# A change to a kernel

A Trainium2 kernel in Tile for eight cores. Each change is traced through the code before it is run; then its result is given, and at the end why.

## The inputs

From the reference program:

~~~python
kernel_name = 'mk_flamingo_gated_d1_seqx_r2_0164e8'
~~~

The reference program's inputs, by name, type and shape, before any split over the cores:

~~~text
x: bfloat16 [4, 2048, 512]
ctx_768: bfloat16 [4, 77, 384]
g_xattn: bfloat16 [1]
g_ffn: bfloat16 [1]
L0_xattn_Wq: bfloat16 [512, 1024]
L0_xattn_Wk: bfloat16 [384, 1024]
L0_xattn_Wv: bfloat16 [384, 1024]
L0_xattn_Wo: bfloat16 [1024, 512]
L0_xattn_bo: bfloat16 [512]
L0_ffn_W: bfloat16 [8, 512, 512]
L0_ffn_b: bfloat16 [8, 512]
L0_ffn_logits: bfloat16 [8]
L0_ffn_u: bfloat16 [8]
~~~

## The kernel

This version passes the check below.

~~~python
import math
from concourse import bass, mybir
from concourse.libnrt import ArmIdentity
from concourse.masks import make_identity
from concourse.kernels.custom_comms.operand import get_peer_info
ACT = mybir.ActivationFunctionType
ALU = mybir.AluOpType
AX = mybir.AxisListType
ENG = mybir.EngineType
BF = mybir.dt.bfloat16
F32 = mybir.dt.float32
U32 = mybir.dt.uint32
H, DH, J = 16, 64, 77
D, CD, ID = 512, 384, 1024
NT = 8
PW = 2 * J
UW = 8 * J
VS = 128 + PW
EPS = 1e-5
SCALE = 0.125
N_ARMS = 128
XG = (2, 2, 4)
HB = 2 * PW
def input_shard_spec():
    return {
        "x": (("core_a", "core_b"), "hbm", None),
        "ctx_768": (("core_a", "core_b"), None, None),
        "L0_xattn_Wq": (None, "hbm"),
        "L0_xattn_Wk": (None, "hbm"),
        "L0_xattn_Wv": (None, "hbm"),
        "L0_xattn_Wo": ("hbm", None),
    }
def _root_table():
    arms = [ArmIdentity(k, n=N_ARMS) for k in range(N_ARMS)]
    return {(a.node_id_4, a.logical): a.pa for a in arms}
def kernel(tc, ins, outs):
    nc = tc.nc
    ins = {k: (v[:] if len(v.shape) == 1 else v[tuple([slice(None)] * len(v.shape))]) for k, v in ins.items()}
    x, ctx = ins["x"], ins["ctx_768"]
    out = outs[0][:, :, :].flatten_outer_dims()
    xin = x.flatten_outer_dims().rearrange("(t p) d -> p t d", p=128)
    roots = _root_table()
    with (
        tc.sbuf_pool(name="const", bufs=1) as cp,
        tc.sbuf_pool(name="stat", bufs=6) as sp,
        tc.sbuf_pool(name="work", bufs=3) as wp,
        tc.psum_pool(name="psS", bufs=2) as psS,
        tc.psum_pool(name="psT", bufs=2) as psT,
        tc.psum_pool(name="psM", bufs=2) as psM,
        tc.collective(replica_groups=[list(range(8))],
                      shared_outs=[(recv := cp.tile([128, 7, NT, D], BF, name="recv"))[:],
                                   (aoth := cp.tile([128, 4, UW + 2], BF, name="aoth"))[:],
                                   (both := cp.tile([128, 5, D], BF, name="both"))[:]], sems=NT + 3) as cc,
        tc.manual_schedule(engines={ENG.PE, ENG.Activation, ENG.DVE, ENG.Pool}),
    ):
        ys = cp.tile([128, NT, D], BF, name="ys")
        x_t = [cp.tile([128, n, D], BF, name=f"xg{i}") for i, n in enumerate(XG)]
        x_sb = [x_t[i][:, j, :] for i, n in enumerate(XG) for j in range(n)]
        ctx_sb = cp.tile([J, CD], BF, name="ctx")
        wk = cp.tile([128, 3, 512], BF, name="wk")
        wq = [cp.tile([128, 4, 256], BF, name=f"wq{i}") for i in range(2)]
        wv = cp.tile([128, 3, 512], BF, name="wv")
        wo = cp.tile([128, 4, D], BF, name="wo")
        wf = cp.tile([128, 4, D], BF, name="wf")
        wfc = cp.tile([128, 4, D], BF, name="wfc")
        bf_bc = cp.tile([128, D], BF, name="bf_bc")
        bo_sb = cp.tile([1, D], BF, name="bo_sb")
        g_sb = cp.tile([128, 2], BF, name="g_sb")
        lu = cp.tile([1, 2, 8], BF, name="lu")
        def xload(i):
            t0 = sum(XG[:i])
            (nc.scalar if i == 2 else nc.sync).dma_start(x_t[i][:], xin[:, t0:t0 + XG[i], :])
        nc.scalar.dma_start(wk[:], ins["L0_xattn_Wk"].rearrange("(c p) n -> p c n", p=128))
        nc.scalar.preload_act_table_set("natural_log_exp_and_others")
        nc.scalar.dma_start(g_sb[:, 0:1], ins["g_xattn"].partition_broadcast(128))
        nc.scalar.dma_start(g_sb[:, 1:2], ins["g_ffn"].partition_broadcast(128))
        nc.scalar.dma_start(lu[:, 0, :], ins["L0_ffn_logits"].unsqueeze(0))
        nc.scalar.dma_start(lu[:, 1, :], ins["L0_ffn_u"].unsqueeze(0))
        nc.sync.dma_start(ctx_sb[:], ctx[0])
        for i in range(2):
            nc.sync.dma_start(wq[i][:], ins["L0_xattn_Wq"].rearrange("(c p) n -> p c n", p=128)
                              [:, :, i * 256:(i + 1) * 256])
        xload(0)
        nc.sync.dma_start(wv[:], ins["L0_xattn_Wv"].rearrange("(c p) n -> p c n", p=128))
        nc.sync.dma_start(bo_sb[:], ins["L0_xattn_bo"].unsqueeze(0))
        nc.sync.dma_start(wo[:], ins["L0_xattn_Wo"].rearrange("(c p) n -> p c n", p=128))
        xload(1)
        ident = cp.tile([128, 128], BF, name="ident")
        make_identity(nc, ident[:])
        kbd = cp.tile([128, 4, PW], BF, name="kbd")
        vz = cp.tile([128, 4 * VS], BF, name="vz")
        bown = cp.tile([128, 5, D], BF, name="bown")
        aown = cp.tile([128, 4, UW + 2], BF, name="aown")
        nc.gpsimd.memset(aown[:, :, UW:UW + 2], 1.0)
        ab, bb = [aown, aoth], [bown, both]
        wqT = cp.tile([128, 4, D], BF, name="wqT")
        xTs = [cp.tile([128, 4, 128], BF, name=f"xT{t}") for t in range(NT)]
        ctxT = cp.tile([128, 3, J], BF, name="ctxT")
        warm = cp.tile([128, 512], BF, name="warm")
        nc.vector.memset(warm[:].bitcast(U32), 0)
        epsb = cp.tile([128, 1], F32, name="epsb")
        nc.vector.memset(epsb[:], EPS)
        lnsc = cp.tile([128, 1], F32, name="lnsc")
        nc.vector.memset(lnsc[:], math.log(SCALE))
        nmean = cp.tile([128, 128], BF, name="nmean")
        nc.vector.memset(nmean[:], -1.0 / D)
        nc.vector.memset(kbd[:].bitcast(U32), 0)
        nc.vector.memset(vz[:].bitcast(U32), 0)
        NP = 4
        pbuf = []
        for i in range(NP):
            pb = cp.tile([128, 5 * 128], BF, name=f"pb{i}")
            nc.vector.memset(pb[:, UW:], 0.0)
            if i % 2 == 0:
                nc.vector.memset(pb[:, UW:UW + 1], 1.0)
            pbuf.append(pb)
        bsel = cp.tile([1, 128], BF, name="bsel")
        nc.vector.memset(bsel[:], 0.0)
        th = cp.tile([128, 2], F32, name="th")
        def gates(step):
            if step == 0:
                nc.scalar.activation(th[:], g_sb[:], ACT.Exp, scale=2.0)
                nc.gpsimd.tensor_scalar(th[:], th[:], 1.0, None, ALU.add)
            else:
                nc.vector.reciprocal(th[:], th[:])
                nc.gpsimd.tensor_scalar(th[:], th[:], -2.0, 1.0, ALU.mult, ALU.add)
                r = UW - 4 * 128
                nc.gpsimd.tensor_copy(bsel[:, r:r + 1], th[0:1, 0:1])
        sel = cp.tile([1, 64], F32, name="sel")
        lmax, lsum, gum, z, mx = sel[:, 0:1], sel[:, 1:2], sel[:, 8:16], sel[:, 16:24], sel[:, 24:32]
        ex = sel[:, 32:40]
        idx = cp.tile([1, 8], U32, name="idx")
        def expert(step):
            if step == 0:
                nc.vector.tensor_reduce(lmax, lu[:, 0, :], AX.X, ALU.max)
                nc.gpsimd.tensor_tensor(z, lu[:, 0, :], lmax.to_broadcast([1, 8]), ALU.subtract)
            elif step == 1:
                nc.scalar.activation(gum, lu[:, 1, :], ACT.Ln)
                nc.scalar.activation(ex, z, ACT.Exp)
                nc.scalar.activation(gum, gum, ACT.Ln, scale=-1.0)
            elif step == 2:
                nc.vector.tensor_reduce(lsum, ex, AX.X, ALU.add)
            elif step == 3:
                nc.scalar.activation(lsum, lsum, ACT.Ln)
                nc.gpsimd.tensor_tensor(z, z, lsum.to_broadcast([1, 8]), ALU.subtract)
                nc.gpsimd.tensor_tensor(z, z, gum, ALU.subtract)
            else:
                nc.vector.max(mx, z)
                nc.vector.max_index(idx[:], mx, z)
                e = nc.sync.value_load(idx[0:1, 0:1], min_val=0, max_val=7)
                nc.sync.dma_start(
                    wf[:], ins["L0_ffn_W"][bass.ds(e, 1), :, :].rearrange("o (c p) n -> p (o c) n", p=128))
                nc.sync.dma_start(
                    bf_bc[:], ins["L0_ffn_b"][bass.ds(e, 1), :].rearrange("o d -> (o d)").partition_broadcast(128))
        def warm_up(n):
            ps = psM.tile([128, 512], F32, tag="M", name="warm_ps")
            for _ in range(n):
                nc.tensor.matmul(ps[:], warm[:, 0:128], warm[:], start=True, stop=True)
        def stats(src, ag):
            st = sp.tile([128, 6], F32, tag="bst", name="bst")
            nc.vector.bn_stats(st[:], src)
            nc.vector.bn_aggr(ag, st[:])
        sx = cp.tile([128, NT], F32, name="sx")
        sxx = cp.tile([128, NT], F32, name="sxx")
        rs1 = cp.tile([128, NT], F32, name="rs1")
        junk = cp.tile([128, D], BF, name="junk")
        def ln1_sq(t):
            nc.scalar.activation(junk[:], x_sb[t], ACT.Square, accum_out=sxx[:, t:t + 1])
        def ln1_mean(t):
            s1 = sx[:, t:t + 1]
            nc.scalar.activation(s1, s_ps[t, 0][:, 1, HB:HB + 1], ACT.Square, scale=1.0 / D)
            nc.gpsimd.tensor_scalar(s1, s1, -1.0, EPS, ALU.mult, ALU.add)
        def ln1_rstd(t):
            rs = rs1[:, t:t + 1]
            nc.scalar.activation(rs, sxx[:, t:t + 1], ACT.Ln, bias=sx[:, t:t + 1], scale=1.0 / D)
            nc.scalar.activation(rs, rs, ACT.Exp, bias=lnsc[:], scale=-0.5)
        xT_ps = {}
        def xT(t):
            xT_ps[t] = psT.tile([128, 5, 128], BF, tag="T", name="xT_ps")
            for k in range(4):
                nc.tensor.transpose(xT_ps[t][:, k, :], x_sb[t][:, k * 128:(k + 1) * 128], ident[:])
        def xT_copy(t, eng=nc.scalar.copy):
            eng(xTs[t][:], xT_ps[t][:, 0:4, :])
        wm = cp.tile([128, 4], F32, name="wm")
        wm_ps = psS.tile([128, 2, 512], F32, tag="S", name="wm_ps")
        def wq_mean(j):
            for i in (2 * j, 2 * j + 1):
                for k in range(4):
                    nc.tensor.matmul(wm_ps[:, j, i:i + 1], wq[j][:, k, (i % 2) * 128:(i % 2 + 1) * 128],
                                     nmean[:, 0:1], start=k == 0, stop=k == 3)
            nc.vector.tensor_copy(wm[:, 2 * j:2 * j + 2], wm_ps[:, j, 2 * j:2 * j + 2])
        def wq_t(i):
            pool, tag = (psT, "T") if i % 2 else (psM, "M")
            ps = pool.tile([128, 5, 128], BF, tag=tag, name="wT_ps")
            for k in range(4):
                nc.tensor.transpose(ps[:, k, :], wq[i // 2][:, k, (i % 2) * 128:(i % 2 + 1) * 128], ident[:])
            dst, src = wqT[:, i, :].rearrange("p (k r) -> p k r", k=4), ps[:, 0:4, :]
            if i % 2:
                nc.scalar.activation(dst, src, ACT.Identity, bias=wm[:, i:i + 1])
            else:
                nc.vector.tensor_scalar(dst, src, wm[:, i:i + 1], None, ALU.add)
        def afold(c):
            if c == 2:
                ps = [psM.tile([128, 512], F32, tag="M", name="a_ps") for _ in range(2)]
            else:
                a2 = psS.tile([128, 2, 512], F32, tag="S", name="a_ps")
                ps = [a2[:, 0, :], a2[:, 1, :]]
            for i in range(4):
                nc.tensor.matmul(ps[i // 2][:, (i % 2) * PW:(i % 2 + 1) * PW],
                                 wqT[:, i, c * 128:(c + 1) * 128], kbd[:, i, :], start=True, stop=True)
            lo = nc.scalar.copy(aown[:, c, 0:HB], ps[0][:, 0:HB])
            hi = nc.vector.tensor_copy(aown[:, c, HB:UW], ps[1][:, 0:HB])
            tc.declare_no_dep(hi.ins, lo.ins, reason="they use different banks and columns")
        def ctx_t():
            ct = psT.tile([128, 5, 128], BF, tag="T", name="cT_ps")
            for k in range(3):
                nc.tensor.transpose(ct[:, k, :J], ctx_sb[:, k * 128:(k + 1) * 128], ident[:J, :J])
            nc.vector.tensor_copy(ctxT[:], ct[:, 0:3, :J])
        def proj(w):
            ps = psT.tile([128, 320], F32, tag="T", name="kv_ps")
            for i in range(4):
                for k in range(3):
                    nc.tensor.matmul(ps[:, i * J:(i + 1) * J], w[:, k, i * 128:(i + 1) * 128],
                                     ctxT[:, k, :], start=k == 0, stop=k == 2)
            return ps[:, 0:4 * J].rearrange("p (i j) -> p i j", i=4)
        def kproj():
            src = proj(wk)
            lo = nc.scalar.copy(kbd[0:64, :, 0:J], src[0:64])
            hi = nc.vector.tensor_copy(kbd[64:128, :, J:PW], src[64:128])
            tc.declare_no_dep(hi.ins, lo.ins, reason="they use different partitions")
        def vproj():
            src = proj(wv)
            dst = vz[:].rearrange("p (i w) -> p i w", w=VS)
            lo = nc.scalar.mul(dst[0:64, :, 0:J], src[0:64], th[0:64, 0:1])
            hi = nc.vector.tensor_scalar(dst[64:128, :, J:PW], src[64:128], th[64:128, 0:1], None, ALU.mult)
            tc.declare_no_dep(hi.ins, lo.ins, reason="they use different partitions")
        def bfold(c):
            pool, tag = (psT, "T") if c % 2 else (psM, "M")
            ps = pool.tile([128, 512], F32, tag=tag, name="b_ps")
            prs = [i for i in (c - 1, c) if 0 <= i < 4]
            for n, i in enumerate(prs):
                w0 = i * 256 + (c - i) * 128
                nc.tensor.matmul(ps[:], vz[:, w0:w0 + 128], wo[:, i, :],
                                 start=n == 0, stop=n == len(prs) - 1 and c < 4)
            if c == 4:
                nc.tensor.matmul(ps[:], bsel[:], bo_sb[:], start=False, stop=True)
            if c % 2:
                nc.vector.tensor_copy(bown[:, c, :], ps[:])
            else:
                nc.scalar.copy(bown[:, c, :], ps[:])
        def swap(dst, src, sem):
            for arm in tc.SwitchCoreId([ENG.Pool], n=N_ARMS):
                pi = get_peer_info(arm.pa, roots[(arm.node_id_4, arm.logical ^ 1)])
                cc.remote_dma(dst[:], src[:], remote_sem=sem, pid=pi.peer_pid,
                              routing_id=pi.peer_routing_id, dma_engine_mask=pi.peer_dma_mask)
                back = get_peer_info(roots[(arm.node_id_4, arm.logical ^ 1)], arm.pa)
                cc.wait_inc(sem, bin(back.peer_dma_mask).count("1"), acquire=[dst[:]])
        s_ps, pes, sms, pbs, pts, o_ps, x2s, x2Ts, x2ps = {}, {}, {}, {}, {}, {}, {}, {}, {}
        def s_mm(t, u):
            ps = s_ps[t, u] = psS.tile([128, 2, 512], F32, tag="S", name="s_ps")
            for k in range(4):
                for b in range(2):
                    n = HB + 1 if (u, b) == (0, 1) else HB
                    nc.tensor.matmul(ps[:, b, 0:n], xTs[t][:, k, :], ab[u][:, k, b * HB:b * HB + n],
                                     start=k == 0, stop=False, skip_group_check=True)
        nms, p_ps = {}, {}
        def s_max(t, u):
            nm = nms[t, u] = sp.tile([128, 8], BF, tag="nm", name="nm")
            sv = s_ps[t, u][:, :, 0:2 * PW]
            nc.vector.tensor_reduce(nm[:], sv.rearrange("p b (h j) -> p b h j", j=J), AX.X, ALU.max,
                                    negate=True)
        def s_sub(t, u):
            for b in range(2):
                nc.tensor.matmul(s_ps[t, u][:, b, 0:2 * PW], ident[:],
                                 nms[t, u][:, 4 * b:4 * b + 4].unsqueeze(2).to_broadcast([128, 4, J]),
                                 start=False, stop=True, skip_group_check=True)
        diffs = {}
        def s_sub_dve(t, u):
            df = diffs[t, u] = wp.tile([128, UW], F32, tag="df", name="df")
            nc.vector.tensor_tensor(df[:].rearrange("p (b h j) -> p b h j", b=2, j=J),
                                    s_ps[t, u][:, :, 0:2 * PW].rearrange("p b (h j) -> p b h j", j=J),
                                    nms[t, u][:].rearrange("p (b h) -> p b h", b=2).unsqueeze(3)
                                    .to_broadcast([128, 2, 4, J]), ALU.add)
        def s_exp(t, u):
            pe = pes[t, u] = wp.tile([128, UW], BF, tag="pe", name="pe")
            if (t, u) in diffs:
                nc.scalar.activation(pe[:], diffs[t, u][:], ACT.Exp, scale=rs1[:, t:t + 1])
                return
            nc.scalar.activation(pe[:].rearrange("p (b n) -> p b n", b=2), s_ps[t, u][:, :, 0:2 * PW],
                                 ACT.Exp, scale=rs1[:, t:t + 1])
        def s_sum(t, u):
            sm = sms[t, u] = sp.tile([128, 8], F32, tag="sm", name="sm")
            nc.vector.tensor_reduce(sm[:], pes[t, u][:].rearrange("p (h j) -> p h j", j=J), AX.X, ALU.add)
        def s_rec(t, u):
            nc.vector.reciprocal(sms[t, u][:], sms[t, u][:])
        def s_norm(t, u):
            pb = pbs[t, u] = pbuf[2 * (t % 2) + u]
            eng = nc.vector if (t, u) == (NT - 1, 1) else nc.gpsimd
            eng.tensor_tensor(pb[:, 0:UW].rearrange("p (h j) -> p h j", j=J),
                                    pes[t, u][:].rearrange("p (h j) -> p h j", j=J),
                                    sms[t, u][:].unsqueeze(2).to_broadcast([128, 8, J]), ALU.mult)
        def p_t(t, u):
            pt = psT.tile([128, 5, 128], BF, tag="T", name="pT_ps")
            for c in range(5):
                nc.tensor.transpose(pt[:, c, :], pbs[t, u][:, c * 128:(c + 1) * 128], ident[:])
            p_ps[t, u] = pt
        def p_copy(t, u):
            pts[t, u] = wp.tile([128, 5, 128], BF, tag="pts", name="pts")
            nc.scalar.copy(pts[t, u][:], p_ps[t, u][:])
        def out_mm(t, u, cs=range(5)):
            if u == 0:
                if t == NT - 1:
                    o_ps[t] = psS.tile([128, 2, 512], F32, tag="S", name="o7_ps")[:, 0, :]
                else:
                    o_ps[t] = psM.tile([128, 512], F32, tag="M", name="o_ps")
            for c in cs:
                nc.tensor.matmul(o_ps[t][:], pts[t, u][:, c, :], bb[u][:, c, :], start=u == 0 and c == 0,
                                 stop=u == 1 and c == 4)
        r2s, x1bs, f_ps = {}, {}, {}
        def resid(t):
            x2s[t] = wp.tile([128, D], BF, tag="x2", name="x1")
            nc.vector.tensor_tensor(x2s[t][:], o_ps[t][:], x_sb[t], ALU.add)
        ag2 = {}
        def ln2_stats(t):
            ag2[t] = sp.tile([128, 2], F32, tag="bag", name="bag")
            stats(x2s[t][:], ag2[t][:])
        def ln2_rstd(t):
            r = r2s[t] = sp.tile([128, 1], F32, tag="rs", name="rs")
            nc.scalar.activation(r[:], ag2[t][:, 1:2], ACT.Ln, bias=epsb[:])
            nc.scalar.activation(r[:], r[:], ACT.Exp, scale=-0.5)
        def add_bias(t):
            x1bs[t] = wp.tile([128, D], F32, tag="x1b", name="x1b")
            nc.gpsimd.tensor_tensor(x1bs[t][:], x2s[t][:], bf_bc[:], ALU.add)
        def x2_t(t):
            x2ps[t] = psT.tile([128, 5, 128], BF, tag="T", name="x2T_ps")
            for k in range(4):
                nc.tensor.transpose(x2ps[t][:, k, :], x2s[t][:, k * 128:(k + 1) * 128], ident[:])
        def x2_copy(t):
            x2Ts[t] = wp.tile([128, 4, 128], BF, tag="x2T", name="x2T")
            nc.scalar.copy(x2Ts[t][:], x2ps[t][:, 0:4, :])
        def ffn_mm(t):
            f_ps[t] = psM.tile([128, 512], F32, tag="M", name="f_ps")
            for k in range(4):
                nc.tensor.matmul(f_ps[t][:], x2Ts[t][:, k, :], wfc[:, k, :], start=k == 0, stop=k == 3)
        def ffn_add(t):
            nc.vector.scalar_tensor_tensor(ys[:, t, :], f_ps[t][:], r2s[t][:, 0:1], x1bs[t][:], ALU.mult, ALU.add)
        rows = out[1024:, :].rearrange("(s t p) d -> p s t d", s=7, t=NT)
        def send(t):
            groups = [(1, 4, cc.sems[t]), (4, 8, cc.sems[NT])] if t == NT - 1 else [(1, 8, cc.sems[t])]
            for arm in tc.SwitchCoreId([ENG.Pool, ENG.SP], n=N_ARMS):
                r = arm.logical % 8
                root = roots[(arm.node_id_4, arm.logical - r)]
                if r:
                    pi = get_peer_info(arm.pa, root)
                    (sem,) = [g[2] for g in groups if g[0] <= r < g[1]]
                    cc.remote_dma(recv[:, r - 1, t, :], ys[:, t, :], remote_sem=sem,
                                  pid=pi.peer_pid, routing_id=pi.peer_routing_id,
                                  dma_engine_mask=pi.peer_dma_mask)
                else:
                    if t == 0:
                        cc.wait_entry_barrier(synchronizes=[recv[:]])
                    nc.sync.dma_start(out[t * 128:(t + 1) * 128, :], ys[:, t, :])
                    for lo, hi, sem in groups:
                        inc = 0
                        for s in range(lo, hi):
                            src = roots[(arm.node_id_4, arm.logical + s)]
                            inc += bin(get_peer_info(src, arm.pa).peer_dma_mask).count("1")
                        cc.wait_inc(sem, inc, acquire=[recv[:, lo - 1:hi - 1, t, :]])
                    for lo, hi, sem in groups:
                        nc.sync.dma_start(rows[:, lo - 1:hi - 1, t, :], recv[:, lo - 1:hi - 1, t, :])
        warm_up(6)
        ctx_t()
        warm_up(1)
        kproj()
        wq_mean(0)
        wq_t(0)
        wq_t(1)
        wq_mean(1)
        wq_t(2)
        wq_t(3)
        xT(0)
        xT_copy(0, nc.vector.tensor_copy)
        gates(0)
        for c in range(4):
            afold(c)
            if c == 2:
                gates(1)
        swap(aoth, aown, cc.sems[NT + 1])
        vproj()
        s_mm(0, 0)
        ln1_sq(0)
        ln1_mean(0)
        ln1_rstd(0)
        xT(1)
        s_max(0, 0)
        xT_copy(1)
        expert(0)
        bfold(0)
        expert(1)
        bfold(1)
        s_sub(0, 0)
        s_exp(0, 0)
        bfold(2)
        expert(2)
        expert(3)
        xload(2)
        bfold(3)
        bfold(4)
        s_sum(0, 0)
        s_rec(0, 0)
        s_norm(0, 0)
        swap(both, bown, cc.sems[NT + 2])
        expert(4)
        s_mm(0, 1)
        s_max(0, 1)
        ln1_sq(1)
        s_mm(1, 0)
        ln1_mean(1)
        p_t(0, 0)
        p_copy(0, 0)
        xT(2)
        s_sub(0, 1)
        s_exp(0, 1)
        xT_copy(2)
        wmean = cp.tile([128, D], BF, name="wmean")
        def wf_mean():
            ps = psM.tile([128, 512], F32, tag="M", name="wf_ps")
            for k in range(4):
                nc.tensor.matmul(ps[:], nmean[:], wf[:, k, :], start=k == 0, stop=k == 3)
            nc.scalar.copy(wmean[:], ps[:])
        def wf_scale():
            nc.vector.tensor_scalar(wf[:], wf[:], th[:, 1:2], None, ALU.mult)
            nc.vector.tensor_scalar(bf_bc[:], bf_bc[:], th[:, 1:2], None, ALU.mult)
        def wf_center():
            for k in range(4):
                nc.vector.tensor_tensor(wfc[:, k, :], wf[:, k, :], wmean[:], ALU.add)
        def do(f, t, *a):
            if 0 <= t < NT:
                f(t, *a)
        def tail(t):
            x1 = x2s[t] = wp.tile([128, D], BF, tag="x2", name="x1")
            xt = x2Ts[t] = wp.tile([128, 4, 128], BF, tag="x2T", name="x2T")
            for b in range(2):
                cols = slice(b * 256, b * 256 + 256)
                nc.vector.tensor_tensor(x1[:, cols], o_ps[t][:, cols], x_sb[t][:, cols], ALU.add)
                ps = psT.tile([128, 5, 128], BF, tag="T", name="x2T_ps")
                for k in (2 * b, 2 * b + 1):
                    nc.tensor.transpose(ps[:, k, :], x1[:, k * 128:(k + 1) * 128], ident[:])
                nc.scalar.copy(xt[:, 2 * b:2 * b + 2, :], ps[:, 2 * b:2 * b + 2, :])
            add_bias(t)
            ln2_stats(t)
            ln2_rstd(t)
            fs = []
            for b in range(2):
                f = psM.tile([128, 512], F32, tag="M", name="f_ps")
                fs.append(f)
            for k in range(4):
                for b in range(2):
                    nc.tensor.matmul(fs[b][:, 0:256], xt[:, k, :], wfc[:, k, b * 256:b * 256 + 256],
                                     start=k == 0, stop=k == 3)
            for b in range(2):
                cols = slice(b * 256, b * 256 + 256)
                nc.vector.scalar_tensor_tensor(ys[:, t, cols], fs[b][:, 0:256], r2s[t][:, 0:1],
                                               x1bs[t][:, cols], ALU.mult, ALU.add)
            send(t)
        for t in range(NT - 1):
            if t:
                s_mm(t + 1, 0)
                ln1_mean(t + 1)
                resid(t - 1)
            s_sum(t, 1)
            s_rec(t, 1)
            s_norm(t, 1)
            if t:
                add_bias(t - 1)
            s_max(t + 1, 0)
            s_sub_dve(t + 1, 0)
            if t == 0:
                wf_scale()
            do(ln2_stats, t - 1)
            out_mm(t, 0)
            ln1_rstd(t + 1)
            do(x2_t, t - 1)
            do(x2_copy, t - 1)
            s_exp(t + 1, 0)
            do(xT, t + 3)
            s_mm(t + 1, 1)
            s_sum(t + 1, 0)
            s_rec(t + 1, 0)
            s_norm(t + 1, 0)
            p_t(t, 1)
            p_copy(t, 1)
            if t == 0:
                wf_mean()
            do(xT_copy, t + 3)
            do(ln1_sq, t + 2)
            do(ln2_rstd, t - 1)
            do(ffn_mm, t - 1)
            s_max(t + 1, 1)
            last = t == NT - 2
            if not last:
                s_sub_dve(t + 1, 1)
            do(ffn_add, t - 1)
            do(send, t - 1)
            if t == 0:
                wf_center()
            out_mm(t, 1, range(3))
            if last:
                s_sub(t + 1, 1)
            out_mm(t, 1, range(3, 5))
            s_exp(t + 1, 1)
            p_t(t + 1, 0)
            p_copy(t + 1, 0)
        t = NT - 1
        resid(t - 1)
        add_bias(t - 1)
        x2_t(t - 1)
        x2_copy(t - 1)
        out_mm(t, 0)
        s_sum(t, 1)
        s_rec(t, 1)
        s_norm(t, 1)
        p_t(t, 1)
        p_copy(t, 1)
        ln2_stats(t - 1)
        ln2_rstd(t - 1)
        ffn_mm(t - 1)
        ffn_add(t - 1)
        send(t - 1)
        out_mm(t, 1)
        tail(t)
~~~

## The check

Each version is built for the chip and then run in the instruction-level simulator with its race detector on. The run must end, and the outputs must be finite and agree with the reference within bounds. A version can fail by a data race, a semaphore race, a deadlock, NaN or inf, wrong values, a read of memory that it has not written, or a refusal by the build. The simulator fills memory that was never written with NaN and refuses most reads of bytes that still belong to an earlier tile. Tile gives a tile its slot at its first write; tiles of one tag take their slots in the order in which the code first writes them, while other ready work may be reordered; a deadlock over slots is found when the kernel is built.

## Change 1, to the kernel above

~~~diff
--- before.py
+++ after.py
@@ -50,7 +50,7 @@
         tc.collective(replica_groups=[list(range(8))],
                       shared_outs=[(recv := cp.tile([128, 7, NT, D], BF, name="recv"))[:],
                                    (aoth := cp.tile([128, 4, UW + 2], BF, name="aoth"))[:],
-                                   (both := cp.tile([128, 5, D], BF, name="both"))[:]], sems=NT + 3) as cc,
+                                   (both := cp.tile([128, 5, D], BF, name="both"))[:]], sems=NT + 4) as cc,
         tc.manual_schedule(engines={ENG.PE, ENG.Activation, ENG.DVE, ENG.Pool}),
     ):
         ys = cp.tile([128, NT, D], BF, name="ys")
@@ -190,15 +190,19 @@
                                      nmean[:, 0:1], start=k == 0, stop=k == 3)
             nc.vector.tensor_copy(wm[:, 2 * j:2 * j + 2], wm_ps[:, j, 2 * j:2 * j + 2])
         def wq_t(i):
-            pool, tag = (psT, "T") if i % 2 else (psM, "M")
-            ps = pool.tile([128, 5, 128], BF, tag=tag, name="wT_ps")
-            for k in range(4):
-                nc.tensor.transpose(ps[:, k, :], wq[i // 2][:, k, (i % 2) * 128:(i % 2 + 1) * 128], ident[:])
-            dst, src = wqT[:, i, :].rearrange("p (k r) -> p k r", k=4), ps[:, 0:4, :]
-            if i % 2:
-                nc.scalar.activation(dst, src, ACT.Identity, bias=wm[:, i:i + 1])
-            else:
-                nc.vector.tensor_scalar(dst, src, wm[:, i:i + 1], None, ALU.add)
+            dst = wqT[:, i, :].rearrange("p (k r) -> p k r", k=4)
+            for k0, k1 in ((0, 2), (2, 4)) if i == 3 else ((0, 4),):
+                act = i % 2 and k0 == 0
+                pool, tag = (psT, "T") if act else (psM, "M")
+                ps = pool.tile([128, 5, 128], BF, tag=tag, name="wT_ps")
+                for k in range(k0, k1):
+                    nc.tensor.transpose(ps[:, k, :], wq[i // 2][:, k, (i % 2) * 128:(i % 2 + 1) * 128], ident[:])
+                if act:
+                    lo = nc.scalar.activation(dst[:, k0:k1], ps[:, k0:k1], ACT.Identity, bias=wm[:, i:i + 1])
+                else:
+                    hi = nc.vector.tensor_scalar(dst[:, k0:k1], ps[:, k0:k1], wm[:, i:i + 1], None, ALU.add)
+            if i == 3:
+                tc.declare_no_dep(hi.ins, lo.ins, reason="they use different columns")
         def afold(c):
             if c == 2:
                 ps = [psM.tile([128, 512], F32, tag="M", name="a_ps") for _ in range(2)]
@@ -244,7 +248,7 @@
                                  start=n == 0, stop=n == len(prs) - 1 and c < 4)
             if c == 4:
                 nc.tensor.matmul(ps[:], bsel[:], bo_sb[:], start=False, stop=True)
-            if c % 2:
+            if c in (0, 1, 3):
                 nc.vector.tensor_copy(bown[:, c, :], ps[:])
             else:
                 nc.scalar.copy(bown[:, c, :], ps[:])
@@ -310,9 +314,18 @@
         def out_mm(t, u, cs=range(5)):
             if u == 0:
                 if t == NT - 1:
-                    o_ps[t] = psS.tile([128, 2, 512], F32, tag="S", name="o7_ps")[:, 0, :]
+                    o_ps[t] = psS.tile([128, 2, 512], F32, tag="S", name="o7_ps")
                 else:
                     o_ps[t] = psM.tile([128, 512], F32, tag="M", name="o_ps")
+            if t == NT - 1:
+                for b in range(2):
+                    cols = slice(b * 256, b * 256 + 256)
+                    if u == 0:
+                        nc.tensor.matmul(o_ps[t][:, b, 0:256], ident[:], x_sb[t][:, cols], start=True, stop=False)
+                    for c in cs:
+                        nc.tensor.matmul(o_ps[t][:, b, 0:256], pts[t, u][:, c, :], bb[u][:, c, cols], start=False,
+                                         stop=u == 1 and c == 4)
+                return
             for c in cs:
                 nc.tensor.matmul(o_ps[t][:], pts[t, u][:, c, :], bb[u][:, c, :], start=u == 0 and c == 0,
                                  stop=u == 1 and c == 4)
@@ -346,7 +359,7 @@
             nc.vector.scalar_tensor_tensor(ys[:, t, :], f_ps[t][:], r2s[t][:, 0:1], x1bs[t][:], ALU.mult, ALU.add)
         rows = out[1024:, :].rearrange("(s t p) d -> p s t d", s=7, t=NT)
         def send(t):
-            groups = [(1, 4, cc.sems[t]), (4, 8, cc.sems[NT])] if t == NT - 1 else [(1, 8, cc.sems[t])]
+            groups = [(1, 4, cc.sems[t]), (4, 8, cc.sems[t + 2 + t % 2])] if t >= NT - 2 else [(1, 8, cc.sems[t])]
             for arm in tc.SwitchCoreId([ENG.Pool, ENG.SP], n=N_ARMS):
                 r = arm.logical % 8
                 root = roots[(arm.node_id_4, arm.logical - r)]
@@ -396,28 +409,28 @@
         xT_copy(1)
         expert(0)
         bfold(0)
-        expert(1)
         bfold(1)
         s_sub(0, 0)
         s_exp(0, 0)
+        expert(1)
         bfold(2)
-        expert(2)
-        expert(3)
-        xload(2)
-        bfold(3)
-        bfold(4)
         s_sum(0, 0)
         s_rec(0, 0)
         s_norm(0, 0)
-        swap(both, bown, cc.sems[NT + 2])
+        expert(2)
+        expert(3)
+        bfold(3)
+        bfold(4)
+        xload(2)
+        swap(both, bown, cc.sems[NT + 3])
+        s_mm(0, 1)
         expert(4)
-        s_mm(0, 1)
+        p_t(0, 0)
         s_max(0, 1)
+        s_mm(1, 0)
+        p_copy(0, 0)
         ln1_sq(1)
-        s_mm(1, 0)
         ln1_mean(1)
-        p_t(0, 0)
-        p_copy(0, 0)
         xT(2)
         s_sub(0, 1)
         s_exp(0, 1)
@@ -427,13 +440,13 @@
             ps = psM.tile([128, 512], F32, tag="M", name="wf_ps")
             for k in range(4):
                 nc.tensor.matmul(ps[:], nmean[:], wf[:, k, :], start=k == 0, stop=k == 3)
-            nc.scalar.copy(wmean[:], ps[:])
+            nc.scalar.mul(wmean[:], ps[:], th[:, 1:2])
         def wf_scale():
-            nc.vector.tensor_scalar(wf[:], wf[:], th[:, 1:2], None, ALU.mult)
-            nc.vector.tensor_scalar(bf_bc[:], bf_bc[:], th[:, 1:2], None, ALU.mult)
+            nc.vector.tensor_scalar(wfc[:], wf[:], th[:, 1:2], None, ALU.mult)
         def wf_center():
-            for k in range(4):
-                nc.vector.tensor_tensor(wfc[:, k, :], wf[:, k, :], wmean[:], ALU.add)
+            nc.gpsimd.tensor_scalar(bf_bc[:], bf_bc[:], th[:, 1:2], None, ALU.mult)
+            for k in range(4):
+                (nc.gpsimd if k == 3 else nc.vector).tensor_tensor(wfc[:, k, :], wfc[:, k, :], wmean[:], ALU.add)
         def do(f, t, *a):
             if 0 <= t < NT:
                 f(t, *a)
@@ -442,7 +455,12 @@
             xt = x2Ts[t] = wp.tile([128, 4, 128], BF, tag="x2T", name="x2T")
             for b in range(2):
                 cols = slice(b * 256, b * 256 + 256)
-                nc.vector.tensor_tensor(x1[:, cols], o_ps[t][:, cols], x_sb[t][:, cols], ALU.add)
+                if b:
+                    hi = nc.vector.tensor_copy(x1[:, cols], o_ps[t][:, 1, 0:256])
+                    tc.declare_no_dep(hi.ins, lo.ins, reason="they use different columns")
+                else:
+                    lo = nc.scalar.copy(x1[:, cols], o_ps[t][:, 0, 0:256])
+            for b in range(2):
                 ps = psT.tile([128, 5, 128], BF, tag="T", name="x2T_ps")
                 for k in (2 * b, 2 * b + 1):
                     nc.tensor.transpose(ps[:, k, :], x1[:, k * 128:(k + 1) * 128], ident[:])
@@ -521,9 +539,9 @@
         s_rec(t, 1)
         s_norm(t, 1)
         p_t(t, 1)
-        p_copy(t, 1)
         ln2_stats(t - 1)
         ln2_rstd(t - 1)
+        p_copy(t, 1)
         ffn_mm(t - 1)
         ffn_add(t - 1)
         send(t - 1)
~~~

### Trace

1. The hunks in order.
 - `sems=NT + 3` becomes `NT + 4`, so the indices are 0..11.
 - `wq_t(3)` is split into two halves: psT with ScalarE for k 0..1, psM with VectorE for k 2..3, plus `declare_no_dep`.
 - `bfold(0)` evacuates on VectorE.
 - `out_mm(7, ...)` uses both banks of an S tile, with x added through an identity matmul.
 - `send(t)` for t>=6 has two groups, the second on `cc.sems[t + 2 + t % 2]`.
 - The prologue is reordered, and `swap(both)` moves to `sems[NT+3]`.
 - `wf_mean`, `wf_scale` and `wf_center` apply the gate differently.
 - `tail` drops the residual add and copies the two halves on ScalarE and VectorE.
 - `p_copy(7,1)` moves after `ln2_rstd(6)`.

2. Semaphores. For t=6, 6+2+0 = 8 = NT. For t=7, 7+2+1 = 10 = NT+2. `swap(aoth)` uses NT+1 = 9 and `swap(both)` uses NT+3 = 11. Sends 0..7 use 0..7 for the first group. All twelve indices 0..11 are distinct, and `sems=12` covers them. Sender side: `(sem,) = [g[2] for g in groups if g[0] <= r < g[1]]` gives exactly one semaphore for r in 1..7, and the root counts the same ranges (1..3 and 4..7). Was NT+2 left in use by the old swap? No, that line now reads `cc.sems[NT + 3]`. Closed.

3. `wq_t(3)`. Loop precedence: `for k0, k1 in ((0, 2), (2, 4)) if i == 3 else ((0, 4),)` is a conditional expression over the iterable. For i=0, `act = 0 and ...` is 0: psM, VectorE, k 0..3. For i=1, act is True: psT, ScalarE. For i=2, VectorE. For i=3 the first half uses psT on ScalarE and binds `lo`; the second has act False, psM on VectorE, and binds `hi`. Both are local and bound when i==3.
 `dst[:, k0:k1]` is [128,2,128] and `ps[:, k0:k1]` is [128,2,128]. Columns 0..255 and 256..511 of wqT[:,3,:] are disjoint, and the PSUM tiles are distinct, so the removed dependency hides nothing. `wm[:, 3:4]` was written by `wq_mean(1)` earlier; both only read it. The tile [128,5,128] BF is 1280 bytes, within one bank.

4. Slots of M there: warm_ps (6), warm_ps (1), wT(0), wT(2), wT(3b), then a_ps twice in `afold(2)`. wT(3b) waits for wT(0)'s reader, done earlier. T: ctx, kv, wT(1), wT(3a), xT(0), and each reader precedes in code. In `afold(2)`, two M tiles need wT(2) and wT(3b) released; their VectorE readers come earlier. Closed. Does `afold(c)` wait for both halves? Its matmul at i=3 reads `wqT[:, 3, c*128:...]`; c=0,1 depend on `lo`, c=2,3 on `hi`, both tracked writes.

5. `bfold(0)` on VectorE: program order on VectorE now is `s_max(0,0)`, xT copies on ACT, `expert(0)` tensor_reduce, bfold(0), bfold(1). M slot for b_ps(0) follows a_ps; T slot for b_ps(1) follows xT(1). `xT_copy(1)` is issued before. Values unchanged: a [128,512] PSUM to BF copy.

6. The prologue order on each engine under `manual_schedule` of PE, ACT, DVE and Pool.
 PE: bfold(0), bfold(1), s_sub(0,0), bfold(2), bfold(3), bfold(4), s_mm(0,1), p_t(0,0), s_mm(1,0), xT(2), s_sub(0,1).
 ACT: xT_copy(1), s_exp(0,0), the three of expert(1), bfold(2) copy, expert(3) Ln, bfold(4) copy, xload(2) DMA, then p_copy(0,0), ln1_sq(1), ln1_mean(1), s_exp(0,1).
 DVE: bfold(0), bfold(1), s_sum, s_rec, expert(2), bfold(3), expert(4) max, s_max(0,1).
 Pool: expert(0) z, s_norm(0,0), expert(3) two, swap(both).
 - expert(2) reads `ex` from expert(1), which is earlier in code. expert(3) reads lsum. expert(4) reads z. No cycle.
 - Pool: s_norm(0,0) needs s_rec, which needs s_exp(0,0), which needs s_sub(0,0), which needs s_max(0,0). No data wait on expert.

7. S slots: bufs=2, tile [128,2,512] F32 is two banks each, four in all; psT 2 and psM 2 make 8. S tiles in order: wm_ps, a_ps(0), a_ps(1), a_ps(3), s(0,0), s(0,1), s(1,0). s(1,0) needs s(0,0) released: last reader s_exp(0,0), earlier. But `ln1_mean(0)` also reads s_ps[0,0], earlier. s_mm(1,0) comes before p_copy, and its dependence is on s_exp(0,0) and xT_copy(1); both are earlier on ACT. Is `s_ps[1,0]` bank 1 column HB read in `ln1_mean(1)` after s_mm(1,0)? Yes, and ln1_mean(1) comes after. Closed.
 T slots: b_ps(3), p_t(0,0), xT(2). p_t(0,0) takes a slot after b_ps(1)'s reader on DVE; xT(2) takes that of b_ps(3), read by bfold(3) copy. Then xT_copy(2) frees later. No cycle.

8. Does swap(both) on Pool block PE? Pool waits for peer's bown; both cores execute alike. s_mm(0,1) reads aoth only, acquired by the first swap. p_t(0,0) needs s_norm(0,0), on Pool ahead of swap(both). The xload(2) DMA goes on ACT's queue; x_t[2] holds tiles 4..7, first read at xT(4) later. Written before in code. `expert(4)` on SP is after swap; its DMAs are on SP, not waiting on Pool beyond z.

9. `wf` gating. Originally wf was scaled by g, then wmean = -mean of scaled wf, and wfc = wf*g + wmean. Now code order in t=0: `wf_scale()` writes wfc = wf*g; `wf_mean` computes -mean(wf) and multiplies by `th[:, 1:2]`; `wf_center` adds. Values agree up to rounding. th is [128,2] F32, final after gates(1). `nc.scalar.mul(wmean[:], ps[:], th[:, 1:2])` has the form of `nc.scalar.mul(dst..., th[0:64, 0:1])` in vproj.
 bf_bc scaling moved to `wf_center` at the end of trip t=0 on Pool. First reader of bf_bc is `add_bias(t-1)` at t=1, after. bf_bc is read also nowhere else. ScalarE/VectorE/Pool operands are in SBUF; the gpsimd tensor_scalar with a [128,1] F32 scalar is SBUF-only. GpSimd tensor_tensor on wfc[:,3,:] and wmean is SBUF. First read of wfc after `wf_center`: `ffn_mm(0)` at t=1, tracked. Different k rows of wfc do not conflict.
 M slots in t=0: out_mm(0,0) creates o_ps(0), wf_mean creates wf_ps, both M. Then at t=1 out_mm(1,0) takes wf_ps's slot, freed before o_ps(0)'s. Unchanged from before.

10. `out_mm(7,0)`: o7 is an S tile of two banks. For each b: the identity matmul on `x_sb[7][:, cols]`, start=True into bank b columns 0..255, then five chunks with start=False. ident.T @ x equals x: out [128,256]. Then out_mm(7,1) adds with stop at c==4. The Trainium skill's PSUM page says `first_mm` clears the whole 2 KiB bank in the quadrants written, so two groups open in one bank and quadrant that both use `first_mm` would clash. Here b=0 and b=1 lie in different banks: 512 F32 is 2048 bytes, so `[:, b, ...]` starts at bank b. Safe. Operands: pts [128,128] BF by bb [128,256] BF. The rest of the bank is not read.
 cs is `range(5)`, reused in both b loops without exhaustion.

11. S slot of o7: the S order is ..., s(7,0), s(7,1), o7. o7 needs s(7,0)'s slot: readers are s_max, s_sub_dve(7,0), and ln1_mean(7), all before. s_sub_dve is the last at t=6. First write is the identity matmul of out_mm(7,0), in the code after. Closed.

12. `tail`: b=0 binds `lo` on ScalarE before b=1 uses it. `hi` depends on x1 columns 256..511, `lo` on 0..255; PSUM banks 0 and 1 of o7. Removing the edge between them is safe: the skill's PSUM page lets ScalarE and VectorE read different banks at once. Does each copy wait for PE? Each reads bank b after the matmuls with stop. PE's b=0 group in out_mm(7,1) precedes the b=1 group; `lo` can start during b=1 writes, in a different bank. Is the slot claim of x1 a problem: tag x2, bufs=3, tile x1(7) first written by `lo`, needing x1(4) released. x1(4)'s readers (x2_t(4), add_bias(4), ln2_stats(4)) were at t=5. But `hi` on DVE, with its edge to `lo` dropped, also needs that slot free. x1(4)'s readers: Pool add_bias(4), PE x2_t(4), DVE stats.

13. Could `hi` write before Pool's read of x1(4) is ordered? `hi` reads o7, which waits on PE matmuls of out_mm(7,1), which come after ffn_mm(6) on PE; the latter follows x2_t(4) in-order. Pool: add_bias(4) precedes on Pool the s_norm(6,0), whose result PE's p_t(6,0) consumes before out_mm(7,1). So the release is ordered through PE in any case, even if the wait stays only on `lo`.

14. `tail` transposes: `ps` T tiles; b loop as before. ln2_stats(7) reads x1 whole; add_bias reads x1 and bf_bc. The residual is now added in PSUM F32 and rounds once, in the copy to x1: no loss. Later `p_copy(7,1)` after `ln2_rstd(6)` on ACT: ln2_rstd(6) needs ln2_stats(6) on DVE, which needs resid(6), not p_copy(7,1). x2_copy(6) precedes. On PE, p_t(7,1) precedes ffn_mm(6); T slot after x2_t(6) and p_t(7,0), both with copies issued. No cycle.

15. `send(6)` with two groups: the root waits on Pool or SP, then DMAs `rows[:, 0:3, 6, :]` and `[:, 3:7, 6, :]`. recv rows acquired match. A hold on Pool at send(6) delays tail's add_bias(7) at the root, but senders' send(6) does not depend on the root's later work. Closed.

16. SBUF: no new tile is added. No fault was found. The riskiest new access is the pair of tail copies with the dependency removed, closed by `o_ps[t][:, 1, 0:256]` and bank 0 being separate and x1's columns disjoint. Next is the new semaphore index, closed by `sems=NT + 4`. The forecast is a pass.

Verdict before the run: it passes the check (chance of passing: 83 in 100).

### Result

The version passed the check.

## Why change 1 passed

A near version failed with a data race:

~~~text
concourse.bass_interp.WorkerRaceCondition: Worker process crashed during simulation: 1 (exit code 1), 2 (exit code 1), 3 (exit code 1), 4 (exit code 1), 5 (exit code 1), 6 (exit code 1), 7 (exit code 1), 8 (exit code 1)
[cut]
~~~

From that version to this one:

~~~diff
--- before.py
+++ after.py
@@ -191,14 +191,15 @@
             nc.vector.tensor_copy(wm[:, 2 * j:2 * j + 2], wm_ps[:, j, 2 * j:2 * j + 2])
         def wq_t(i):
-            pool, tag = (psT, "T") if i % 2 else (psM, "M")
-            ps = pool.tile([128, 5, 128], BF, tag=tag, name="wT_ps")
-            for k in range(4):
-                nc.tensor.transpose(ps[:, k, :], wq[i // 2][:, k, (i % 2) * 128:(i % 2 + 1) * 128], ident[:])
-            dst, src = wqT[:, i, :].rearrange("p (k r) -> p k r", k=4), ps[:, 0:4, :]
-            na = 0 if i % 2 == 0 else 2 if i == 3 else 4
-            if na:
-                lo = nc.scalar.activation(dst[:, 0:na], src[:, 0:na], ACT.Identity, bias=wm[:, i:i + 1])
-            if na < 4:
-                hi = nc.vector.tensor_scalar(dst[:, na:4], src[:, na:4], wm[:, i:i + 1], None, ALU.add)
+            dst = wqT[:, i, :].rearrange("p (k r) -> p k r", k=4)
+            for k0, k1 in ((0, 2), (2, 4)) if i == 3 else ((0, 4),):
+                act = i % 2 and k0 == 0
+                pool, tag = (psT, "T") if act else (psM, "M")
+                ps = pool.tile([128, 5, 128], BF, tag=tag, name="wT_ps")
+                for k in range(k0, k1):
+                    nc.tensor.transpose(ps[:, k, :], wq[i // 2][:, k, (i % 2) * 128:(i % 2 + 1) * 128], ident[:])
+                if act:
+                    lo = nc.scalar.activation(dst[:, k0:k1], ps[:, k0:k1], ACT.Identity, bias=wm[:, i:i + 1])
+                else:
+                    hi = nc.vector.tensor_scalar(dst[:, k0:k1], ps[:, k0:k1], wm[:, i:i + 1], None, ALU.add)
             if i == 3:
                 tc.declare_no_dep(hi.ins, lo.ins, reason="they use different columns")
@@ -314,10 +315,18 @@
             if u == 0:
                 if t == NT - 1:
-                    o_ps[t] = psS.tile([128, 2, 512], F32, tag="S", name="o7_ps")[:, 0, :]
-                    nc.tensor.matmul(o_ps[t][:], ident[:], x_sb[t], start=True, stop=False)
+                    o_ps[t] = psS.tile([128, 2, 512], F32, tag="S", name="o7_ps")
                 else:
                     o_ps[t] = psM.tile([128, 512], F32, tag="M", name="o_ps")
+            if t == NT - 1:
+                for b in range(2):
+                    cols = slice(b * 256, b * 256 + 256)
+                    if u == 0:
+                        nc.tensor.matmul(o_ps[t][:, b, 0:256], ident[:], x_sb[t][:, cols], start=True, stop=False)
+                    for c in cs:
+                        nc.tensor.matmul(o_ps[t][:, b, 0:256], pts[t, u][:, c, :], bb[u][:, c, cols], start=False,
+                                         stop=u == 1 and c == 4)
+                return
             for c in cs:
-                nc.tensor.matmul(o_ps[t][:], pts[t, u][:, c, :], bb[u][:, c, :], start=u == 0 and c == 0 and t < NT - 1,
+                nc.tensor.matmul(o_ps[t][:], pts[t, u][:, c, :], bb[u][:, c, :], start=u == 0 and c == 0,
                                  stop=u == 1 and c == 4)
         r2s, x1bs, f_ps = {}, {}, {}
@@ -448,8 +457,8 @@
                 cols = slice(b * 256, b * 256 + 256)
                 if b:
-                    hi = nc.vector.tensor_copy(x1[:, cols], o_ps[t][:, cols])
+                    hi = nc.vector.tensor_copy(x1[:, cols], o_ps[t][:, 1, 0:256])
                     tc.declare_no_dep(hi.ins, lo.ins, reason="they use different columns")
                 else:
-                    lo = nc.scalar.copy(x1[:, cols], o_ps[t][:, cols])
+                    lo = nc.scalar.copy(x1[:, cols], o_ps[t][:, 0, 0:256])
             for b in range(2):
                 ps = psT.tile([128, 5, 128], BF, tag="T", name="x2T_ps")
~~~

The code breaks most easily where `declare_no_dep` removes the ordering between a ScalarE and a VectorE access. The rule comes from the Trainium skill's PSUM page: two engines must not access one bank and quadrant at the same time, reads against reads included, even at disjoint columns. The reason "they use different columns" covers the SBUF destination only. The two sources must lie in separate banks or, as in `kproj`, in separate quadrants.

In the passing version, `wq_t(3)` gives each half its own tile: T for k 0..1, read by `nc.scalar.activation`, and M for k 2..3, read by `nc.vector.tensor_scalar`. In `tail`, `o_ps[t][:, 0, 0:256]` and `o_ps[t][:, 1, 0:256]` are 2048 bytes apart, so they are in two banks. `out_mm(7, ...)` opens one accumulation group in each.

The near version had one `ps` in `wq_t(3)`, read as `src[:, 0:na]` and `src[:, na:4]` with `na` = 2. Its tail read both halves of `[:, 0, :]`, also one bank. In each place the edge between the two readers was removed. The cut message reports `WorkerRaceCondition` on workers 1 to 8 and names no pair. `wq_t(3)` is the likely first report because it runs first. Whether the tail pair alone fails is not run.

The original kernel's `wq_t` had one reader per tile, and its tail had only VectorE reading `o_ps`.

On a chip. No chip run of this version is shown, and a pass in the simulator leaves that open.

The trace in hindsight. The forecast was right. Steps 3, 10 and 12 decided it: separate tiles in `wq_t(3)`, separate banks in `out_mm` and the tail, and disjoint destination columns.

Step 8 is false in "Pool waits for peer's bown": `cc.wait_inc` by default executes nothing and holds no engine; later accesses to `both` wait.

Step 15 is false in "The root waits on Pool or SP" and "A hold on Pool at send(6) delays tail's add_bias(7)": `cc.wait_inc` holds neither engine, and this core's later accesses to `recv` wait, here the `nc.sync.dma_start` reads on SP.

Step 9 is false in "ScalarE/VectorE/Pool operands are in SBUF" as far as ScalarE goes: `nc.scalar.mul(wmean[:], ps[:], th[:, 1:2])` reads `ps` in PSUM, which ScalarE may do. The VectorE and Pool operands of `wf_scale` and `wf_center` are in SBUF.

The pass settles the doubts over semaphore indices, slot cycles and the moved `bf_bc` scaling for the simulator.

To carry over. When a change splits one PSUM evacuation between ScalarE and VectorE and drops the edge between them, check that the two sources lie in different banks (or quadrants), as well as that the destinations are disjoint.
